# Start-up: weight loads split into an early and a later set, with zero fills reordered to let loads begin sooner

A Trainium2 kernel in raw Bass, reviewed for correctness before it was run.

## The reference

~~~python
import numpy as np
import jax
import jax.numpy as jnp
def _softmax(x, axis=-1):
    return jax.nn.softmax(x, axis=axis)
def _gelu(x):
    return jax.nn.gelu(x, approximate=True)
def _silu(x):
    return jax.nn.silu(x)
def _sigmoid(x):
    return jax.nn.sigmoid(x)
def _layernorm(x, axis=-1, eps=1e-05):
    m = jnp.mean(x, axis=axis, keepdims=True)
    v = jnp.var(x, axis=axis, keepdims=True)
    return (x - m) / jnp.sqrt(v + eps)
def _scatter_add(tgt, idx, src, axis=0):
    return tgt.at[idx].add(src)
def _segment_sum(src, seg, n):
    return jax.ops.segment_sum(src, seg, n)
kernel_name = 'mk_seq_preln_d1_jaxref_r8_ece8f1'
def setup_inputs(seed: int=0):
    np.random.seed(seed)
    _w = jnp.asarray
    def _L0_attn_setup():
        import jax, jax.numpy as jnp
        import numpy as np
        import math
        N_HEAD = 16
        V_HEAD = 32
        NOPE = 32
        ROPE_D = 64
        KEEP = 32
        EPS = 1e-06
        def _freqs(T, dim=ROPE_D, theta=10000.0):
            f = 1.0 / theta ** (jnp.arange(0, dim, 2, dtype=jnp.float32) / dim)
            t = jnp.arange(T, dtype=jnp.float32)
            a = jnp.outer(t, f)
            return (jnp.cos(a), jnp.sin(a))
        def _rope(x, cos, sin):
            S = x.shape[-2]
            c = cos[:S][None, None]
            s = sin[:S][None, None]
            x1, x2 = jnp.split(x, 2, axis=-1)
            return jnp.concatenate([x1 * c - x2 * s, x1 * s + x2 * c], axis=-1)
        def _rms(x, g, eps=EPS):
            return x * jax.lax.rsqrt(jnp.mean(x * x, axis=-1, keepdims=True) + eps) * g
        def _attn(q, k, v, causal):
            scale = 1.0 / math.sqrt(q.shape[-1])
            s = jnp.einsum('bhqd,bhkd->bhqk', q, k) * scale
            if causal:
                Tq, Tk = (s.shape[-2], s.shape[-1])
                mask = jnp.tril(jnp.ones((Tq, Tk), dtype=bool))
                s = jnp.where(mask, s, jnp.finfo(s.dtype).min)
            return jnp.einsum('bhqk,bhkd->bhqd', jax.nn.softmax(s, axis=-1), v)
        def _forward(x, w_cq, g_qnorm, w_dq_nope, w_dq_rope, w_ckv, g_kvnorm, w_dk_nope, w_dv, w_krope, w_imp, w_selk, w_selv, w_wink, w_winv, w_gate, w_proj):
            B, T, C = x.shape
            cos, sin = _freqs(T)
            nq = _rms(x @ w_cq, g_qnorm)
            q_nope = (nq @ w_dq_nope).reshape(B, T, N_HEAD, NOPE).transpose(0, 2, 1, 3)
            q_rope = (nq @ w_dq_rope).reshape(B, T, N_HEAD, ROPE_D).transpose(0, 2, 1, 3)
            q_rope = _rope(q_rope, cos, sin)
            q = jnp.concatenate([q_nope, q_rope], axis=-1)
            gate = jax.nn.softmax((x @ w_gate).mean(axis=1), axis=-1)
            ckv = _rms(x @ w_ckv, g_kvnorm)
            k_nope = (ckv @ w_dk_nope).reshape(B, T, N_HEAD, NOPE).transpose(0, 2, 1, 3)
            v1 = (ckv @ w_dv).reshape(B, T, N_HEAD, V_HEAD).transpose(0, 2, 1, 3)
            k_rope = (x @ w_krope).reshape(B, T, 1, ROPE_D).transpose(0, 2, 1, 3) / N_HEAD
            k_rope = _rope(k_rope, cos, sin)
            k1 = jnp.concatenate([k_nope, jnp.broadcast_to(k_rope, (B, N_HEAD, T, ROPE_D))], axis=-1)
            scores = (x @ w_imp)[..., 0]
            _, idx = jax.lax.top_k(scores, KEEP)
            idx = jnp.sort(idx, axis=1)
            sel = jnp.take_along_axis(x, idx[:, :, None], axis=1)
            ks = (sel @ w_selk).reshape(B, KEEP, N_HEAD, NOPE + ROPE_D).transpose(0, 2, 1, 3)
            vs = (sel @ w_selv).reshape(B, KEEP, N_HEAD, V_HEAD).transpose(0, 2, 1, 3)
            ks = jnp.concatenate([ks[..., :NOPE], _rope(ks[..., NOPE:], cos, sin)], axis=-1)
            kw = (x @ w_wink).reshape(B, T, N_HEAD, NOPE + ROPE_D).transpose(0, 2, 1, 3)
            vw = (x @ w_winv).reshape(B, T, N_HEAD, V_HEAD).transpose(0, 2, 1, 3)
            kw = jnp.concatenate([kw[..., :NOPE], _rope(kw[..., NOPE:], cos, sin)], axis=-1)
            a1 = _attn(q, k1, v1, causal=True)
            a2 = _attn(q, ks, vs, causal=False)
            a3 = _attn(q, kw, vw, causal=True)
            g = gate[:, :, None, None, None]
            out = g[:, 0] * a1 + g[:, 1] * a2 + g[:, 2] * a3
            out = out.transpose(0, 2, 1, 3).reshape(B, T, N_HEAD * V_HEAD)
            return out @ w_proj
        key = jax.random.key(seed)
        ks = jax.random.split(key, 20)
        B, T, C = (2, 128, 128)
        q_lora, kv_lora = (96, 32)
        std = 0.02
        def w(k, shape):
            return jax.random.normal(k, shape, dtype=jnp.float32) * std
        return {'x': jax.random.normal(ks[0], (B, T, C), dtype=jnp.float32), 'w_cq': w(ks[1], (C, q_lora)), 'g_qnorm': jnp.ones((q_lora,), jnp.float32), 'w_dq_nope': w(ks[2], (q_lora, N_HEAD * NOPE)), 'w_dq_rope': w(ks[3], (q_lora, N_HEAD * ROPE_D)), 'w_ckv': w(ks[4], (C, kv_lora)), 'g_kvnorm': jnp.ones((kv_lora,), jnp.float32), 'w_dk_nope': w(ks[5], (kv_lora, N_HEAD * NOPE)), 'w_dv': w(ks[6], (kv_lora, N_HEAD * V_HEAD)), 'w_krope': w(ks[7], (C, ROPE_D)), 'w_imp': w(ks[8], (C, 1)), 'w_selk': w(ks[9], (C, N_HEAD * (NOPE + ROPE_D))), 'w_selv': w(ks[10], (C, N_HEAD * V_HEAD)), 'w_wink': w(ks[11], (C, N_HEAD * (NOPE + ROPE_D))), 'w_winv': w(ks[12], (C, N_HEAD * V_HEAD)), 'w_gate': w(ks[13], (C, 3)), 'w_proj': w(ks[14], (N_HEAD * V_HEAD, C))}
    _L0_attn_in = _L0_attn_setup()
    def _L0_ffn_setup():
        import jax, jax.numpy as jnp
        import numpy as np
        B, L, D = (1, 256, 128)
        E, H, G, K = (64, 32, 64, 16)
        def _grouped_routing_scores(router_scores):
            T, En = router_scores.shape
            Tq = T // G
            budget = Tq * K
            order = jnp.argsort(-router_scores, axis=0)
            sorted_vals = jnp.take_along_axis(router_scores, order, axis=0)
            group_score = sorted_vals.reshape(Tq, G, En).sum(axis=1)
            _, top_flat = jax.lax.top_k(group_score.reshape(-1), budget)
            gmask = jnp.zeros((Tq * En,), bool).at[top_flat].set(True).reshape(Tq, En)
            mask_sorted = jnp.broadcast_to(gmask[:, None, :], (Tq, G, En)).reshape(T, En)
            mask = jnp.zeros((T, En), bool).at[order, jnp.arange(En)[None, :]].set(mask_sorted)
            fs = jnp.where(mask, router_scores, 0.0)
            return fs / (fs.sum(axis=-1, keepdims=True) + 1e-06)
        key = jax.random.key(seed)
        ks = jax.random.split(key, 6)
        s = lambda k, shape, scale: jax.random.normal(k, shape, jnp.float32) * scale
        return {'x': jax.random.normal(ks[0], (B, L, D), jnp.float32), 'Wr': s(ks[1], (D, E), D ** (-0.5)), 'br': jnp.zeros((E,), jnp.float32), 'Wup': s(ks[2], (E, D, H), D ** (-0.5)), 'bup': jnp.zeros((E, H), jnp.float32), 'Wgate': s(ks[3], (E, D, H), D ** (-0.5)), 'bgate': jnp.zeros((E, H), jnp.float32), 'Wdown': s(ks[4], (E, H, D), H ** (-0.5)), 'bdown': jnp.zeros((E, D), jnp.float32)}
    _L0_ffn_in = _L0_ffn_setup()
    _d = {'L0_attn_x': _L0_attn_in['x'], 'L0_attn_w_cq': _L0_attn_in['w_cq'], 'L0_attn_g_qnorm': _L0_attn_in['g_qnorm'], 'L0_attn_w_dq_nope': _L0_attn_in['w_dq_nope'], 'L0_attn_w_dq_rope': _L0_attn_in['w_dq_rope'], 'L0_attn_w_ckv': _L0_attn_in['w_ckv'], 'L0_attn_g_kvnorm': _L0_attn_in['g_kvnorm'], 'L0_attn_w_dk_nope': _L0_attn_in['w_dk_nope'], 'L0_attn_w_dv': _L0_attn_in['w_dv'], 'L0_attn_w_krope': _L0_attn_in['w_krope'], 'L0_attn_w_imp': _L0_attn_in['w_imp'], 'L0_attn_w_selk': _L0_attn_in['w_selk'], 'L0_attn_w_selv': _L0_attn_in['w_selv'], 'L0_attn_w_wink': _L0_attn_in['w_wink'], 'L0_attn_w_winv': _L0_attn_in['w_winv'], 'L0_attn_w_gate': _L0_attn_in['w_gate'], 'L0_attn_w_proj': _L0_attn_in['w_proj'], 'L0_ffn_Wr': _L0_ffn_in['Wr'], 'L0_ffn_br': _L0_ffn_in['br'], 'L0_ffn_Wup': _L0_ffn_in['Wup'], 'L0_ffn_bup': _L0_ffn_in['bup'], 'L0_ffn_Wgate': _L0_ffn_in['Wgate'], 'L0_ffn_bgate': _L0_ffn_in['bgate'], 'L0_ffn_Wdown': _L0_ffn_in['Wdown'], 'L0_ffn_bdown': _L0_ffn_in['bdown']}
    _x0 = _d['L0_attn_x']
    _d['L0_attn_x'] = jax.random.normal(jax.random.fold_in(jax.random.key(seed), 1), (8, 512, 128), dtype=_x0.dtype)
    del _x0
    return _d
def reference(L0_attn_x, L0_attn_w_cq, L0_attn_g_qnorm, L0_attn_w_dq_nope, L0_attn_w_dq_rope, L0_attn_w_ckv, L0_attn_g_kvnorm, L0_attn_w_dk_nope, L0_attn_w_dv, L0_attn_w_krope, L0_attn_w_imp, L0_attn_w_selk, L0_attn_w_selv, L0_attn_w_wink, L0_attn_w_winv, L0_attn_w_gate, L0_attn_w_proj, L0_ffn_Wr, L0_ffn_br, L0_ffn_Wup, L0_ffn_bup, L0_ffn_Wgate, L0_ffn_bgate, L0_ffn_Wdown, L0_ffn_bdown):
    def _L0_attn_ref(x, w_cq, g_qnorm, w_dq_nope, w_dq_rope, w_ckv, g_kvnorm, w_dk_nope, w_dv, w_krope, w_imp, w_selk, w_selv, w_wink, w_winv, w_gate, w_proj):
        import jax, jax.numpy as jnp
        import numpy as np
        import math
        N_HEAD = 16
        V_HEAD = 32
        NOPE = 32
        ROPE_D = 64
        KEEP = 32
        EPS = 1e-06
        def _freqs(T, dim=ROPE_D, theta=10000.0):
            f = 1.0 / theta ** (jnp.arange(0, dim, 2, dtype=jnp.float32) / dim)
            t = jnp.arange(T, dtype=jnp.float32)
            a = jnp.outer(t, f)
            return (jnp.cos(a), jnp.sin(a))
        def _rope(x, cos, sin):
            S = x.shape[-2]
            c = cos[:S][None, None]
            s = sin[:S][None, None]
            x1, x2 = jnp.split(x, 2, axis=-1)
            return jnp.concatenate([x1 * c - x2 * s, x1 * s + x2 * c], axis=-1)
        def _rms(x, g, eps=EPS):
            return x * jax.lax.rsqrt(jnp.mean(x * x, axis=-1, keepdims=True) + eps) * g
        def _attn(q, k, v, causal):
            scale = 1.0 / math.sqrt(q.shape[-1])
            s = jnp.einsum('bhqd,bhkd->bhqk', q, k) * scale
            if causal:
                Tq, Tk = (s.shape[-2], s.shape[-1])
                mask = jnp.tril(jnp.ones((Tq, Tk), dtype=bool))
                s = jnp.where(mask, s, jnp.finfo(s.dtype).min)
            return jnp.einsum('bhqk,bhkd->bhqd', jax.nn.softmax(s, axis=-1), v)
        def _forward(x, w_cq, g_qnorm, w_dq_nope, w_dq_rope, w_ckv, g_kvnorm, w_dk_nope, w_dv, w_krope, w_imp, w_selk, w_selv, w_wink, w_winv, w_gate, w_proj):
            B, T, C = x.shape
            cos, sin = _freqs(T)
            nq = _rms(x @ w_cq, g_qnorm)
            q_nope = (nq @ w_dq_nope).reshape(B, T, N_HEAD, NOPE).transpose(0, 2, 1, 3)
            q_rope = (nq @ w_dq_rope).reshape(B, T, N_HEAD, ROPE_D).transpose(0, 2, 1, 3)
            q_rope = _rope(q_rope, cos, sin)
            q = jnp.concatenate([q_nope, q_rope], axis=-1)
            gate = jax.nn.softmax((x @ w_gate).mean(axis=1), axis=-1)
            ckv = _rms(x @ w_ckv, g_kvnorm)
            k_nope = (ckv @ w_dk_nope).reshape(B, T, N_HEAD, NOPE).transpose(0, 2, 1, 3)
            v1 = (ckv @ w_dv).reshape(B, T, N_HEAD, V_HEAD).transpose(0, 2, 1, 3)
            k_rope = (x @ w_krope).reshape(B, T, 1, ROPE_D).transpose(0, 2, 1, 3) / N_HEAD
            k_rope = _rope(k_rope, cos, sin)
            k1 = jnp.concatenate([k_nope, jnp.broadcast_to(k_rope, (B, N_HEAD, T, ROPE_D))], axis=-1)
            scores = (x @ w_imp)[..., 0]
            _, idx = jax.lax.top_k(scores, KEEP)
            idx = jnp.sort(idx, axis=1)
            sel = jnp.take_along_axis(x, idx[:, :, None], axis=1)
            ks = (sel @ w_selk).reshape(B, KEEP, N_HEAD, NOPE + ROPE_D).transpose(0, 2, 1, 3)
            vs = (sel @ w_selv).reshape(B, KEEP, N_HEAD, V_HEAD).transpose(0, 2, 1, 3)
            ks = jnp.concatenate([ks[..., :NOPE], _rope(ks[..., NOPE:], cos, sin)], axis=-1)
            kw = (x @ w_wink).reshape(B, T, N_HEAD, NOPE + ROPE_D).transpose(0, 2, 1, 3)
            vw = (x @ w_winv).reshape(B, T, N_HEAD, V_HEAD).transpose(0, 2, 1, 3)
            kw = jnp.concatenate([kw[..., :NOPE], _rope(kw[..., NOPE:], cos, sin)], axis=-1)
            a1 = _attn(q, k1, v1, causal=True)
            a2 = _attn(q, ks, vs, causal=False)
            a3 = _attn(q, kw, vw, causal=True)
            g = gate[:, :, None, None, None]
            out = g[:, 0] * a1 + g[:, 1] * a2 + g[:, 2] * a3
            out = out.transpose(0, 2, 1, 3).reshape(B, T, N_HEAD * V_HEAD)
            return out @ w_proj
        return _forward(x, w_cq, g_qnorm, w_dq_nope, w_dq_rope, w_ckv, g_kvnorm, w_dk_nope, w_dv, w_krope, w_imp, w_selk, w_selv, w_wink, w_winv, w_gate, w_proj)
    def _L0_ffn_ref(x, Wr, br, Wup, bup, Wgate, bgate, Wdown, bdown):
        import jax, jax.numpy as jnp
        import numpy as np
        B, L, D = (1, 256, 128)
        E, H, G, K = (64, 32, 64, 16)
        def _grouped_routing_scores(router_scores):
            T, En = router_scores.shape
            Tq = T // G
            budget = Tq * K
            order = jnp.argsort(-router_scores, axis=0)
            sorted_vals = jnp.take_along_axis(router_scores, order, axis=0)
            group_score = sorted_vals.reshape(Tq, G, En).sum(axis=1)
            _, top_flat = jax.lax.top_k(group_score.reshape(-1), budget)
            gmask = jnp.zeros((Tq * En,), bool).at[top_flat].set(True).reshape(Tq, En)
            mask_sorted = jnp.broadcast_to(gmask[:, None, :], (Tq, G, En)).reshape(T, En)
            mask = jnp.zeros((T, En), bool).at[order, jnp.arange(En)[None, :]].set(mask_sorted)
            fs = jnp.where(mask, router_scores, 0.0)
            return fs / (fs.sum(axis=-1, keepdims=True) + 1e-06)
        Bx, Lx, Dx = x.shape
        xt = x.reshape(-1, Dx)
        router_scores = jax.nn.softmax(xt @ Wr + br, axis=-1)
        fs = _grouped_routing_scores(router_scores)
        up = jnp.einsum('td,edh->teh', xt, Wup) + bup
        gate = jnp.einsum('td,edh->teh', xt, Wgate) + bgate
        h = jax.nn.silu(up) * gate * fs[:, :, None]
        out = jnp.einsum('teh,ehd->td', h, Wdown) + fs @ bdown
        return out.reshape(Bx, Lx, Dx)
    x = L0_attn_x
    x = x + _L0_attn_ref(_layernorm(x, axis=-1), L0_attn_w_cq, L0_attn_g_qnorm, L0_attn_w_dq_nope, L0_attn_w_dq_rope, L0_attn_w_ckv, L0_attn_g_kvnorm, L0_attn_w_dk_nope, L0_attn_w_dv, L0_attn_w_krope, L0_attn_w_imp, L0_attn_w_selk, L0_attn_w_selv, L0_attn_w_wink, L0_attn_w_winv, L0_attn_w_gate, L0_attn_w_proj)
    x = x + _L0_ffn_ref(_layernorm(x, axis=-1), L0_ffn_Wr, L0_ffn_br, L0_ffn_Wup, L0_ffn_bup, L0_ffn_Wgate, L0_ffn_bgate, L0_ffn_Wdown, L0_ffn_bdown)
    return x
_drawn_inputs = setup_inputs
def setup_inputs(seed=0):
    import zlib
    import numpy as np
    out = dict(_drawn_inputs(seed))
    spreads = {'L0_attn_g_qnorm': (1.0, 0.6),
     'L0_attn_g_kvnorm': (1.0, 0.6),
     'L0_ffn_br': (0.0, 0.304),
     'L0_ffn_bup': (0.0, 0.441),
     'L0_ffn_bgate': (0.0, 0.452),
     'L0_ffn_bdown': (0.0, 0.268)}
    factors = {'L0_attn_w_cq': 8.0,
     'L0_attn_w_dq_nope': 8.0,
     'L0_attn_w_dq_rope': 8.0,
     'L0_attn_w_ckv': 8.0,
     'L0_attn_w_dk_nope': 8.0,
     'L0_attn_w_dv': 8.0,
     'L0_attn_w_krope': 22.874,
     'L0_attn_w_imp': 5.418,
     'L0_attn_w_selk': 8.0,
     'L0_attn_w_selv': 4.951,
     'L0_attn_w_wink': 8.0,
     'L0_attn_w_winv': 8.0,
     'L0_attn_w_gate': 8.0,
     'L0_attn_w_proj': 4.631}
    for name, (base, spread) in spreads.items():
        noise = np.random.default_rng([zlib.crc32(name.encode()), seed]).standard_normal(out[name].shape)
        drawn = base * np.exp(spread * noise) if base else spread * noise
        out[name] = jnp.asarray(drawn.astype(out[name].dtype))
    for name, factor in factors.items():
        out[name] = (out[name] * factor).astype(out[name].dtype)
    return out
~~~

## The kernel before

This version passed the check below.

Parts that the change does not touch are left out, as marked.

~~~python
from contextlib import ExitStack
import numpy as np
import concourse.bass as bass
from concourse import mybir
F32 = mybir.dt.float32
BF16 = mybir.dt.bfloat16
I32 = mybir.dt.int32
ALU = mybir.AluOpType
ACT = mybir.ActivationFunctionType
AX = mybir.AxisListType
P = 128
B, T, C = 8, 512, 128
NH, NOPE, ROPE, VD = 16, 32, 64, 32
QL, KVL, KEEP = 96, 32, 32
CAT = QL + KVL + ROPE
HD = KVL + ROPE + NOPE
KD = ROPE + NOPE
HPG = 4
NG = NH // HPG
TT = T // P
NU = HPG * TT
EXPERTS, HID, GROUP, TOPK = 64, 32, 64, 16
NTOK = B * T
HALF = NTOK // 2
NGR = HALF // GROUP
BUDGET = NTOK // GROUP * TOPK
HT = EXPERTS * HID // P
EPT = P // HID
SORT = 32
NBLK = B // 2
EPS_LN, EPS_RMS, EPS_DEN = 1e-5, 1e-6, 1e-6
MASKED = -1e30
N_P, N_S, N_T = 47, 2, 21
NARROW = NU // 2
PASSES = [(2 << i, (2 << i) >> k) for i in range(9) for k in range(1, i + 2)]
MERGE = 36
PROJ_SLOT = [0, 1, 4, 6]
ROPE_SLOT = [1, 2, 5, 7]
TURN_SLOT = [3, 5, 7, 9]
TAKEN = -3.0e38
BIG = 3.0e38
RSQRT_MAGIC = float(0x5F3759DF)
SCORE_ROUNDS = [27, 23, 19, 15, 11, 7, 3, 0]
INDEX_ROUNDS = [9, 5, 1, 0]
CAND = 15
CONST = {}
# ... lines 47 to 52 left out
NCONST = _at
# ... lines 54 to 67 left out
def build(nc, x, w_cat, w_imp, w_gate, g_q, g_kv, w_q, dqn_t, dkn_t, w_dv, w_wink, w_winv, w_selk, w_selv, w_proj,
          w_r, b_r, w_up, b_up, w_gt, b_gt, w_dn, b_dn, consts, bits, select, out):
    with ExitStack() as ctx:
        def sb(name, shape, dt=F32):
            return ctx.enter_context(nc.sbuf_tensor(name, shape, dt))
        def flag(name, per=1, base=0):
            return Flag(ctx.enter_context(nc.semaphore(name)), per, base)
        banks = ctx.enter_context(nc.psum_tensor("banks", [P, 8, 512], F32))
# ... lines 76 to 127 left out
        gate = sb("gate", [P, 3])
        qk = sb("qk", [P, 2, 2 * HPG, HD])
        ra = sb("ra", [P, 2 * HPG, ROPE])
        rb = sb("rb", [P, 2 * HPG, ROPE])
        qT = sb("qT", [P, 2, HPG, T])
        k3T = sb("k3T", [P, 2, HPG, T])
        v13 = sb("v13", [P, 2, 2, TT, HPG, VD])
        kstok = sb("kstok", [P, HPG, HD])
        ksraw = sb("ksraw", [KEEP, HPG, KD])
        ksT = sb("ksT", [P, HPG, KEEP])
# ... lines 138 to 153 left out
        x2dram = nc.dram_tensor("x2dram", (B, P, T), F32, kind="Internal").ap()
        score_dram = nc.dram_tensor("score_dram", (B, EXPERTS, T), F32, kind="Internal").ap()
        sorted_dram = nc.dram_tensor("sorted_dram", (B, EXPERTS, T), F32, kind="Internal").ap()
# ... lines 157 to 171 left out
        def turned_tile(qt):
            return pTo if qt % 2 else pTe
        dqn = pTo[:].rearrange("p a b c -> p (a b c)")[0:NOPE, 0:NH * QL]
        dkn = pTo[:].rearrange("p a b c -> p (a b c)")[0:NOPE, NH * QL:NH * (QL + KVL)]
        flat = lambda t: t.rearrange("p a b c -> p (a b c)")
        sortA = qT[:, 0].rearrange("p a b -> p (a b)")
# ... lines 178 to 188 left out
        rs = sb("rs", [P, 16])
        cand = sb("cand", [P, CAND])
        cnt = sb("cnt", [P, CAND])
        found = sb("found", [P, CAND + 1])
        x2nT = flat(pTo[:])
        hid = flat(pTe[:]).rearrange("p (n c) -> p n c", c=T)
        siluT, gateT, hT = hid[:, 0:2], hid[:, 2:4], hid[:, 4:6]
        fblk = [p2T, xnT]
        frest = [p2[:].rearrange("p a b -> p (a b)"), attT[:]]
        fpart = prob[:, 0].rearrange("p a b -> p (a b)").bitcast(BF16)[:, 0:3 * T].rearrange("p (i c) -> p i c", i=3)
        fsel = prob[0:3 * SORT, 1].rearrange("p a b -> p (a b)").bitcast(BF16)\
            .rearrange("p (s g c) -> p s g c", s=2, g=EXPERTS // SORT)
        yout = [xn, sq]
        yrec = sb("yrec", [P, 2, TT])
        def K(name, rows=slice(0, P)):
            a, b = CONST[name]
            return cst[rows, a:b]
        ident = K("ident")
        ld_x, ld_w, ld_e = flag("ld_x"), flag("ld_w"), flag("ld_e")
        cast_done, zero_done = flag("cast_done"), flag("zero_done")
        pe_abs, act_abs, gq_ready = flag("pe_abs"), flag("act_abs"), flag("gq_ready")
        dve_p = flag("dve_p", N_P)
        xn_ready, pe_xnT, act_xnT = flag("xn_ready"), flag("pe_xnT"), flag("act_xnT")
        pe_cat, act_cat = flag("pe_cat", 2), flag("act_cat", 2)
        k1_ab, k1_ready = flag("k1_ab"), flag("k1_ready")
        roots_ready, nq_ready, k1_summed = flag("roots_ready"), flag("nq_ready"), flag("k1_summed")
        pe_nq, act_nq, pe_k1, act_k1, k1T_ready = (flag("pe_nq"), flag("act_nq"), flag("pe_k1"), flag("act_k1"),
                                                   flag("k1T_ready"))
        pe_imp, imp_read, key_row, pe_key, sel_ready = (flag("pe_imp"), flag("imp_read"), flag("key_row"),
                                                        flag("pe_key"), flag("sel_ready"))
        pe_selT, selT_ready = flag("pe_selT"), flag("selT_ready")
        xsb_ready, gl_ready, act_gl, gates_ready = (flag("xsb_ready"), flag("gl_ready"), flag("act_gl"),
                                                    flag("gates_ready"))
        dve_s = flag("dve_s", N_S)
        pe_q, act_q, pe_k, act_k = flag("pe_q", TT), flag("act_q", TT), flag("pe_k", TT), flag("act_k", TT)
        rope_ab, rope_sum = flag("rope_ab", TT), flag("rope_sum", TT)
        pe_tq, act_tq, pe_tk, act_tk = flag("pe_tq", TT), flag("act_tq", TT), flag("pe_tk", TT), flag("act_tk", TT)
# ... lines 226 to 238 left out
        x2_ready, pe_x2T, act_x2T, spilled = flag("x2_ready"), flag("pe_x2T"), flag("act_x2T"), flag("spilled", 16)
        lg_read = flag("lg_read")
        pe_lg, lg_ready, act_lg, probs_ready = flag("pe_lg"), flag("lg_ready"), flag("act_lg"), flag("probs_ready")
        pe_runs, act_runs, presorted = flag("pe_runs"), flag("act_runs"), flag("presorted", len(PASSES), base=1)
        joined = flag("joined")
        score_kept, runs_kept, ld_runs = flag("score_kept", 16, base=16), flag("runs_kept", 16, base=16), flag("ld_runs")
        dve_r = flag("dve_r")
        cnt_ready, pe_cnt = flag("cnt_ready"), flag("pe_cnt")
        above_ready, above_counted, routed_ready = flag("above_ready"), flag("above_counted"), flag("routed_ready")
        fblk_ready, fpart_ready, fsplit, placed = (flag("fblk_ready", 2), flag("fpart_ready", 2), flag("fsplit", 8),
                                                   flag("placed", 2 * 6 * 16))
        pe_up, act_up, pe_gt, pe_f, gate_mul, h_ready, pe_dn = (
            flag("pe_up", 2 * HT), flag("act_up", 2 * HT), flag("pe_gt", 2 * HT), flag("pe_f", 2 * HT),
            flag("gate_mul", 2 * HT, base=1), flag("h_ready", 2 * HT), flag("pe_dn", 2 * HT, base=1))
        dve_e = flag("dve_e", 4)
        y_scaled, y_ready, stored = flag("y_scaled", 2, base=1), flag("y_ready", 2), flag("stored", 32, base=16)
        block = ctx.enter_context(nc.Block())
        loads = [
            (cst[:], consts), (cbits[:], bits), (wcat[:], w_cat), (wimp[:], w_imp), (wgate[:], w_gate),
            (gq[:, 0:1], g_q), (k1s[0:KVL, :], g_kv), (dqn, dqn_t), (dkn, dkn_t),
            (wq.rearrange("p (h d) -> p h d", h=NH)[:, :, KVL:HD], w_q),
            (wdv, w_dv), (wink, w_wink), (winv, w_winv), (wselk, w_selk), (wselv, w_selv),
            (wproj.rearrange("p (g c) -> p g c", g=NG), w_proj.rearrange("(g p) c -> p g c", p=P)),
            (wr[:], w_r), (brb[:], b_r.partition_broadcast(P)),
            (bup[:], b_up), (bgt[:], b_gt), (bdn[0:EXPERTS, 0, :], b_dn), (bdn[EXPERTS:P, 1, :], b_dn),
        ]
        loads_experts = [(wup, w_up), (wgt, w_gt), (selw[0:3 * SORT], select),
                         (wdn.rearrange("p (m c) -> p m c", m=HT), w_dn.rearrange("(m p) c -> p m c", p=P))]
        @block.sync
        def _(sp):
            sp.sem_inc(stored.sem, stored.base)
            tokens = x.rearrange("(n p) c -> p n c", p=P)
            sp.dma_start(xres[:, 0:TT], tokens[:, 0:TT]).then_inc(ld_x.sem, 16)
            sp.wait_ge(zero_done.sem, 5)
            for dst, src in loads:
                sp.dma_start(dst, src).then_inc(ld_w.sem, 16)
            sp.dma_start(xres[:, TT:], tokens[:, TT:]).then_inc(ld_x.sem, 16)
            def spill(tb):
                sp.wait_ge(act_x2T.sem, act_x2T.at(tb, 1))
                sp.dma_start(x2dram[tb], attT[:]).then_inc(spilled.sem, 16)
            sp.sem_inc(runs_kept.sem, runs_kept.base)
            sp.sem_inc(score_kept.sem, score_kept.base)
            with sp.Fori(1, B) as b:
                tb = b - 1
                spill(tb)
                sp.wait_ge(act_runs.sem, act_runs.at(tb, 1))
                sp.dma_start(score_dram[tb], probT[:]).then_inc(score_kept.sem, 16)
                sp.wait_ge(presorted.sem, presorted.at(tb, len(PASSES)))
                sp.dma_start(sorted_dram[tb], runs[1][:]).then_inc(runs_kept.sem, 16)
            sp.wait_ge(score_kept.sem, 16 * (B - 1) + score_kept.base)
            sp.wait_ge(runs_kept.sem, 16 * (B - 1) + runs_kept.base)
            sp.wait_ge(x_done.sem, B * NG)
            for kept, dst in ((score_dram, score), (sorted_dram, sortA)):
                for half, n in ((0, NBLK), (1, NBLK - 1)):
                    sp.dma_start(dst[half * EXPERTS:(half + 1) * EXPERTS, 0:n * T].rearrange("e (b c) -> e b c", c=T),
                                 kept[half * NBLK:half * NBLK + n].rearrange("b e c -> e b c"))\
                        .then_inc(ld_runs.sem, 16)
            spill(B - 1)
            sp.wait_ge(spilled.sem, 16 * B)
            sp.dma_start(x2nT.rearrange("p (b c) -> p b c", b=B), x2dram.rearrange("b p c -> p b c"))\
                .then_inc(ld_e.sem, 16)
            for dst, src in loads_experts:
                sp.dma_start(dst, src).then_inc(ld_e.sem, 16)
            def place(jj, half):
                for i in range(3):
                    if i < 2:
                        sp.wait_ge(fsplit.sem, fsplit.at(jj, half * 4 + 2 * i + 1))
                    else:
                        sp.wait_ge(fpart_ready.sem, fpart_ready.at(jj, half + 1))
                    for e in range(EXPERTS // SORT):
                        a = half * EXPERTS + e * SORT
                        sp.dma_start(fsel[i * SORT:(i + 1) * SORT, half, e], fpart[a:a + SORT, i])\
                            .then_inc(placed.sem, 16)
            def block_of(jj, last):
                for half in range(2):
                    if half == 0:
                        place(jj, 1)
                    elif not last:
                        place(jj + 1, 0)
                    sp.wait_ge(y_ready.sem, y_ready.at(jj, half + 1))
                    sp.dma_start(out.rearrange("(b t p) c -> b p t c", t=TT, p=P)[half * NBLK + jj],
                                 yout[half][:]).then_inc(stored.sem, 16)
            place(0, 0)
            with sp.Fori(0, NBLK - 1) as jj:
                block_of(jj, False)
            block_of(NBLK - 1, True)
            sp.wait_ge(stored.sem, 16 * B + stored.base)
        @block.gpsimd
        def _(pool):
            pool.memset(k1[:], 0.0).then_inc(zero_done.sem, 1)
            pool.memset(qk[:], 0.0).then_inc(zero_done.sem, 1)
            pool.memset(kstok[:], 0.0).then_inc(zero_done.sem, 1)
            pool.memset(k1s[:], 1.0 / NH).then_inc(zero_done.sem, 1)
            pool.memset(bdn[:], 0.0).then_inc(zero_done.sem, 1)
            def normalise(it, u):
                pool.wait_ge(rec_ready.sem, rec_ready.at(it, u + 1))
                p = probs(u)
                pool.tensor_tensor(p, p, rec[:, u % 2].unsqueeze(2).to_broadcast([P, 2, span(u)]), ALU.mult)\
                    .then_inc(normed.sem, 1)
            def sum_heads(S, t):
                pool.wait_ge(rope_ab.sem, rope_ab.at(S, t + 1))
                pool.tensor_tensor(qk[:, t % 2, :, KVL:KVL + ROPE], ra[:], rb[:], ALU.add).then_inc(rope_sum.sem, 1)
            def sum_selected(S):
                pool.wait_ge(ks_ab.sem, ks_ab.at(S, 1))
                pool.tensor_tensor(kstok[0:KEEP, :, KVL:KVL + ROPE], ra[0:KEEP, 0:HPG], rb[0:KEEP, 0:HPG], ALU.add)\
                    .then_inc(ks_sum.sem, 1)
            def latents(pb):
                pool.wait_ge(roots_ready.sem, roots_ready.at(pb, 1))
                pool.tensor_tensor(pc[:, :, 0:QL], pc[:, :, 0:QL], st[:, 28:32].unsqueeze(2).to_broadcast([P, TT, QL]),
                                   ALU.mult).then_inc(nq_ready.sem, 1)
                pool.tensor_tensor(k1[:, :, 0:KVL], pc[:, :, QL:QL + KVL],
                                   st[:, 32:36].unsqueeze(2).to_broadcast([P, TT, KVL]), ALU.mult)\
                    .then_inc(k1_ready.sem, 1)
            def sum_shared(pb):
                pool.wait_ge(k1_ab.sem, k1_ab.at(pb, 1))
                pool.tensor_tensor(k1[:, :, KVL:KVL + ROPE], ra[:, 0:TT], rb[:, 0:TT], ALU.add)\
                    .then_inc(k1_summed.sem, 1)
            def normalise_selected(S):
                pool.wait_ge(n2_ready.sem, n2_ready.at(S, 1))
                pool.tensor_tensor(p2[:], p2[:], n2[:, 2].unsqueeze(2).to_broadcast([P, TT * HPG, KEEP]), ALU.mult)\
                    .then_inc(p2_ready.sem, 1)
            def group(b, g, first, last):
# ... lines 361 to 384 left out
            for g in range(NG):
                group(0, g, True, False)
            with pool.Fori(1, B - 1) as b:
                for g in range(NG):
                    group(b, g, False, False)
# ... lines 390 to 392 left out
            def block_rows(jj, half):
                if half == 0:
                    pool.wait_ge(pe_dn.sem, pe_dn.at(jj, 0 - HT))
                else:
                    pool.wait_ge(pe_dn.sem, pe_dn.at(jj, 0))
                pool.tensor_copy(fblk[half][:], routed[:, bass.ds(jj * T, T)]).then_inc(fblk_ready.sem, 1)
            def block_of(jj, last):
                for half in range(2):
                    if half == 0:
                        block_rows(jj, 1)
                    elif not last:
                        block_rows(jj + 1, 0)
                    pool.wait_ge(y_scaled.sem, y_scaled.at(jj, half + 1))
                    pool.tensor_tensor(yout[half][:].rearrange("p t c -> p (t c)"),
                                       yout[half][:].rearrange("p t c -> p (t c)"),
                                       xres[:, bass.ds((half * NBLK + jj) * TT, TT), :].rearrange("p t c -> p (t c)"),
                                       ALU.add).then_inc(y_ready.sem, 1)
            pool.wait_ge(routed_ready.sem, 1)
            pool.tensor_copy(fblk[0][:], routed[:, 0:T]).then_inc(fblk_ready.sem, 1)
            pool.wait_ge(routed_ready.sem, 2)
            with pool.Fori(0, NBLK - 1) as jj:
                block_of(jj, False)
            block_of(NBLK - 1, True)
        @block.scalar
        def _(act):
            act.wait_ge(ld_w.sem, 16 * len(loads))
            act.wait_ge(pe_abs.sem, 1)
            act.activation(wq.rearrange("p (h d) -> p h d", h=NH)[:, :, 0:KVL],
                           bank(0)[0:QL, :].rearrange("p (h d) -> p h d", h=NH), ACT.Copy).then_inc(act_abs.sem, 1)
            side = bank(7)
            def xnT_out(pb):
                act.wait_ge(pe_xnT.sem, pe_xnT.at(pb, 1))
                act.activation(xnT[:], bank(3), ACT.Copy).then_inc(act_xnT.sem, 1)
            def cat_out(pb, i):
                act.wait_ge(pe_cat.sem, pe_cat.at(pb, i + 1))
                src = side if i else bank(3)
                if i:
                    act.activation(gl[:, 0:3], src[:, 2 * CAT:2 * CAT + 3], ACT.Copy)
                act.activation(pc[:, 2 * i:2 * i + 2].rearrange("p t c -> p (t c)"), src[:, 0:2 * CAT], ACT.Copy)\
                    .then_inc(act_cat.sem, 1)
            def nq_out(pb):
                if isinstance(pb, int) and pb == 0:
                    act.wait_ge(gq_ready.sem, 1)
                act.wait_ge(pe_nq.sem, pe_nq.at(pb, 1))
                act.activation(nqT[:], side[0:QL, :], ACT.Copy, scale=gq[:, 1:2]).then_inc(act_nq.sem, 1)
            def k1_out(pb):
                act.wait_ge(pe_k1.sem, pe_k1.at(pb, 1))
                act.activation(k1n[:], side, ACT.Copy, scale=k1s[:]).then_inc(act_k1.sem, 1)
            def imp_out(pb):
                act.wait_ge(k1_ab.sem, k1_ab.at(pb, 1))
# ... lines 443 to 451 left out
            def q_out(S, t):
                act.wait_ge(pe_q.sem, pe_q.at(S, t + 1))
                act.activation(qk[:, t % 2, 0:HPG].rearrange("p h d -> p (h d)"), bank(1), ACT.Copy)\
                    .then_inc(act_q.sem, 1)
            def k_out(S, t):
                act.wait_ge(pe_k.sem, pe_k.at(S, t + 1))
                act.activation(qk[:, t % 2, HPG:, KVL:HD],
                               side[:, 0:HPG * KD].rearrange("p (h d) -> p h d", h=HPG), ACT.Copy)\
                    .then_inc(act_k.sem, 1)
# ... lines 461 to 478 left out
            def sel_out(S):
                act.wait_ge(pe_sel.sem, pe_sel.at(S, 1))
                act.activation(ksraw[:].rearrange("p h d -> p (h d)"), side[0:KEEP, 0:HPG * KD], ACT.Copy)
                act.activation(kstok[0:KEEP, :, KVL + ROPE:HD],
                               side[0:KEEP, 0:HPG * KD].rearrange("p (h d) -> p h d", h=HPG)[:, :, ROPE:KD],
                               ACT.Copy).then_inc(act_sel.sem, 1)
# ... lines 485 to 515 left out
            def runs_out(tb, final=False):
                act.wait_ge(pe_runs.sem, pe_runs.at(tb, 1))
                act.wait_ge(presorted.sem, presorted.at(tb, 0))
                act.wait_ge(score_kept.sem, score_kept.at(tb, 0))
                for dst in [probT[:]] + [score[EXPERTS:P, (NBLK - 1) * T:]] * final:
                    dst = dst.rearrange("e (i s c) -> e i s c", s=2, c=P)
                    for s in range(2):
                        src = bank(3)[s * EXPERTS:(s + 1) * EXPERTS, 0:2 * P]
                        act.activation(dst[:, :, s], src.rearrange("e (i c) -> e i c", c=P), ACT.Copy)
                ins = act.activation(parts[0][:], bank(3)[:, 0:2 * P], ACT.Copy)
                ins.then_inc(act_runs.sem, 1)
# ... lines 527 to 578 left out
                            if u == 9:
                                cat_out(b + 1, 1)
                            if u == 12:
                                gate_exp(b + 1)
                        if g == 0 and not first and u == 15:
                            router_exp(b - 1)
                        if g == 1 and not first and u == 1:
                            runs_out(b - 1)
                    if u == 3 and not (first and g == 0):
                        att_out(it - 1, b - 1 if g == 1 and not first else None)
            xnT_out(0)
            cat_out(0, 0)
            cat_out(0, 1)
            gate_exp(0)
            imp_out(0)
            nq_out(0)
            k1_out(0)
            shared_keys(0)
            q_out(0, 0)
            k_out(0, 0)
            for t in range(TT):
                if t < TT - 1:
                    q_out(0, t + 1)
                    k_out(0, t + 1)
                tq_out(0, t, 0)
                tk_out(0, t, 0)
            v3_out(0, 0, 0)
            v1_out(0, 0)
            sel_out(0)
            ksT_out(0)
            s2T_out(0)
            selected_exp(0)
            t2_out(0)
            for g in range(NG):
                group(0, g, True, False)
            with act.Fori(1, B - 1) as b:
                for g in range(NG):
# ... lines 616 to 635 left out
        def _(pe):
            pe.sem_inc(pe_dn.sem, pe_dn.base)
            pe.wait_ge(ld_w.sem, 16 * len(loads))
            pe.wait_ge(cast_done.sem, 2)
            for h in range(NH):
                mm = pe.matmul(bank(0)[0:QL, h * KVL:(h + 1) * KVL], dqn[:, h * QL:(h + 1) * QL],
                               dkn[:, h * KVL:(h + 1) * KVL], start=True, stop=True)
            mm.then_inc(pe_abs.sem, 1)
            pe.wait_ge(act_abs.sem, 1)
            side, side_b, side_c = bank(7), bank(1), bank(3)
            def tile(t):
                return slice(t * P, (t + 1) * P)
            def xnT_in(pb):
                pe.wait_ge(xn_ready.sem, xn_ready.at(pb, 1))
                for t in range(TT):
                    mm = pe.transpose(side_c[:, tile(t)], xn[:, t], ident)
                mm.then_inc(pe_xnT.sem, 1)
            def cat_in(pb, i):
                dst = side if i else side_c
                for t in range(2):
                    mm = pe.matmul(dst[:, t * CAT:(t + 1) * CAT], xnT[:, tile(2 * i + t)], wcat[:],
                                   start=True, stop=True)
                if i:
                    pe.wait_ge(xsb_ready.sem, xsb_ready.at(pb, 1))
                    mm = pe.matmul(dst[:, 2 * CAT:2 * CAT + 3], xsb[:], wgate[:], start=True, stop=True)
                mm.then_inc(pe_cat.sem, 1)
            def imp_in(pb):
                pe.matmul(side[0:1, :], wimp[:], xnT[:], start=True, stop=True).then_inc(pe_imp.sem, 1)
            def nq_in(pb):
                pe.wait_ge(nq_ready.sem, nq_ready.at(pb, 1))
                for t in range(TT):
                    mm = pe.transpose(side[0:QL, tile(t)], pc[:, t, 0:QL], ident)
                mm.then_inc(pe_nq.sem, 1)
            def k1_in(pb):
                pe.wait_ge(k1_ready.sem, k1_ready.at(pb, 1))
                for t in range(TT):
                    mm = pe.transpose(side[:, tile(t)], k1[:, t], ident)
                mm.then_inc(pe_k1.sem, 1)
            def key_in(pb):
                pe.wait_ge(key_row.sem, key_row.at(pb, 1))
                for t in range(TT):
                    mm = pe.matmul(side_c[:, t:t + 1], row_a[:, tile(t)], K("ones", slice(0, 1))[:, 0:1],
                                   start=True, stop=True)
                mm.then_inc(pe_key.sem, 1)
# ... lines 680 to 684 left out
            def q_in(S, t, gn, batch):
                if gn == 0 and t == 0:
                    pe.wait_ge(act_nq.sem, act_nq.at(batch, 1))
                pe.matmul(side_b, nqT[:, tile(t)], wq[:, gn * HPG * HD:(gn + 1) * HPG * HD], start=True, stop=True)\
                    .then_inc(pe_q.sem, 1)
            def k_in(S, t, gn):
# ... lines 691 to 713 left out
            def sel_in(S, gn, batch):
# ... lines 715 to 717 left out
                pe.matmul(side[:, HPG * KD:], selT[:].rearrange("p h k -> p (h k)"),
                          wselv[:, gn * HPG * VD:(gn + 1) * HPG * VD], start=True, stop=True).then_inc(pe_sel.sem, 1)
            def ksT_in(S):
                pe.wait_ge(ks_sum.sem, ks_sum.at(S, 1))
# ... lines 722 to 953 left out
                        if u == 5:
                            pe.wait_ge(x_done.sem, x_done.at(it - 1, 1))
                            key_in(b + 1)
                        if u == 6:
                            selT_in(b + 1)
            xnT_in(0)
            pe.wait_ge(act_xnT.sem, act_xnT.at(0, 1))
            cat_in(0, 0)
            pe.wait_ge(act_cat.sem, act_cat.at(0, 1))
            cat_in(0, 1)
            pe.wait_ge(act_cat.sem, act_cat.at(0, 2))
            imp_in(0)
            pe.wait_ge(imp_read.sem, imp_read.at(0, 1))
            nq_in(0)
            pe.wait_ge(act_nq.sem, act_nq.at(0, 1))
            k1_in(0)
            pe.wait_ge(act_k1.sem, act_k1.at(0, 1))
            q_in(0, 0, 0, 0)
            k_in(0, 0, 0)
            pe.wait_ge(act_q.sem, act_q.at(0, 1))
            q_in(0, 1, 0, 0)
            pe.wait_ge(act_k.sem, act_k.at(0, 1))
            k_in(0, 1, 0)
            pe.wait_ge(act_q.sem, act_q.at(0, 2))
            tq_in(0, 0)
            pe.wait_ge(act_k.sem, act_k.at(0, 2))
            tk_in(0, 0)
            for t in range(1, TT):
                if t < TT - 1:
                    pe.wait_ge(act_tq.sem, act_tq.at(0, t))
                    q_in(0, t + 1, 0, 0)
                    pe.wait_ge(act_tk.sem, act_tk.at(0, t))
                    k_in(0, t + 1, 0)
                    pe.wait_ge(act_q.sem, act_q.at(0, t + 2))
                    tq_in(0, t)
                    pe.wait_ge(act_k.sem, act_k.at(0, t + 2))
                    tk_in(0, t)
# ... lines 991 to 1023 left out
            runs_in(B - 1)
            for n in range(len(SCORE_ROUNDS) + 1 + len(INDEX_ROUNDS)):
                width = 1 if n == len(SCORE_ROUNDS) else CAND
                pe.wait_ge(cnt_ready.sem, n + 1)
                pe.matmul(bank(4)[:, 0:width], K("ones"), cnt[:, 0:width], start=True, stop=True).then_inc(pe_cnt.sem, 1)
# ... lines 1029 to 1034 left out
            pe.matmul(bank(5)[:, 0:1], K("pair"), cabove[:], start=True, stop=True).then_inc(pe_cnt.sem, 1)
            pe.wait_ge(ld_e.sem, 16 * (len(loads_experts) + 1))
            def up(jj, n):
                half, m = divmod(n, HT)
# ... lines 1039 to 1053 left out
            def down(jj, n):
                half, m = divmod(n, HT)
                if m == 0:
# ... lines 1057 to 1061 left out
                    for t in range(TT):
                        pe.matmul(bank(6)[:, t * C:(t + 1) * C], fblk[half][:, t * P:(t + 1) * P], bdn[:, half],
                                  start=(t == 0), stop=False, skip_group_check=True)
                pe.wait_ge(h_ready.sem, h_ready.at(jj, n + 1))
# ... lines 1066 to 1082 left out
        def _(dve):
            dve.wait_ge(ld_w.sem, 16 * len(loads))
            dve.tensor_copy(identb[:], ident).then_inc(cast_done.sem, 1)
            dve.tensor_copy(maskb[:], K("mask")).then_inc(cast_done.sem, 1)
            dve.memset(carrier[:], 0.0)
            dve.tensor_scalar(gq[:, 1:2], gq[:, 0:1], float(KD) ** -0.5, None, ALU.mult).then_inc(gq_ready.sem, 1)
            for f in (gate_mul, y_scaled, presorted):
                dve.sem_inc(f.sem, f.base)
            dve.wait_ge(ld_x.sem, 16)
            side = bank(7)
            def rsqrt(step, v, y, t, parts=(0, 1)):
# ... lines 1094 to 1119 left out
            def rope(src, cosine, sine, a, b_):
                H = ROPE // 2
# ... lines 1122 to 1180 left out
            def rope_heads(S, t):
# ... lines 1182 to 1185 left out
                sn = table("ropeS")[:, t:t + 1].to_broadcast([P, 2 * HPG, ROPE])
                rope(qk[:, t % 2, :, KVL:KVL + ROPE], cs, sn, ra[:], rb[:]).then_inc(rope_ab.sem, 1)
            def vsd_out(S):
                dve.wait_ge(act_sel.sem, act_sel.at(S, 1))
# ... lines 1190 to 1239 left out
            def router_logits(step, tb):
                dve.wait_ge(pe_lg.sem, pe_lg.at(tb, 1))
                dve.tensor_tensor(lg, side[:, 0:TT * EXPERTS].rearrange("p (t e) -> p t e", t=TT),
                                  brb[:].unsqueeze(1).to_broadcast([P, TT, EXPERTS]), ALU.add).then_inc(lg_read.sem, 1)
                dve.wait_ge(lg_read.sem, lg_read.at(tb, 1))
                step(dve.tensor_reduce(st[:, 44:48], lg, AX.X, ALU.max))
# ... lines 1246 to 1268 left out
            def group(b, g, first, last, chains):
                it = b * NG + g
                S = it + 1
# ... lines 1272 to 1357 left out
            for t in range(TT):
                if t == 0:
                    dve.wait_ge(k1_ready.sem, k1_ready.at(0, 1))
                rope_heads(0, t)
            dve.wait_ge(imp_read.sem, imp_read.at(0, 1))
            for _ in range(KEEP // 8):
                top_round(step)
            ranks(step, 0)
            one_hot(step, 0)
            selT_out(0)
            step.close()
            vsd_out(0)
            rope_selected(0)
            step = Chain(dve, dve_s, 0)
            selected_shift(step, 0)
            selected_sum(step, 0)
            step.close()
            dve.wait_ge(ld_x.sem, 32)
            chains = {}
            for g in range(NG):
                group(0, g, True, False, chains)
            with dve.Fori(1, B - 1) as b:
                for g in range(NG):
                    group(b, g, False, False, chains)
            for g in range(NG):
                group(B - 1, g, False, True, chains)
            it = B * NG - 1
            one_over(it, NU - 1)
            turned_out(it, NU - 2)
            turned_out(it, NU - 1)
            add_share(it, B - 1)
            step = Chain(dve, dve_t, B - 1)
            dve.wait_ge(x_done.sem, x_done.at(it, 1))
            for k in range(6):
                norm(step, rows_of(B - 1), k, x2_ready)
            router_logits(step, B - 1)
            router_probs(step, B - 1)
            step.close()
            for k in range(len(PASSES)):
                presort(B - 1, k)
            dve.wait_ge(spilled.sem, 16 * B)
            step = Chain(dve, dve_r, 0)
            dve.wait_ge(ld_runs.sem, 4 * 16)
            dve.wait_ge(presorted.sem, presorted.at(B - 1, len(PASSES)))
            step(dve.tensor_copy(sortA[EXPERTS:P, (NBLK - 1) * T:], runs[1][:]))
            bufs = [sortA, sortB]
            src, dst = sortA, 1
            size = 2 * T
            while size <= HALF:
                step(compare(dve, src, bufs[dst], size, size // 2))
                src, dst = bufs[dst], 1 - dst
                src, dst = halvings(dve, step, src, dst, bufs, size // 2)
                size *= 2
            other = routed
            step(dve.tensor_copy(other[0:EXPERTS, :], src[EXPERTS:P, :]))
            step(dve.tensor_copy(other[EXPERTS:P, :], src[0:EXPERTS, :]))
            dve.tensor_tensor(bufs[dst][0:EXPERTS, :], src[0:EXPERTS, :], other[0:EXPERTS, ::-1], ALU.max)
            step(dve.tensor_tensor(bufs[dst][EXPERTS:P, :], src[EXPERTS:P, :], other[EXPERTS:P, ::-1], ALU.min))
            src, dst = bufs[dst], 1 - dst
            src, dst = halvings(dve, step, src, dst, bufs, HALF)
            srt = src.rearrange("p (g k) -> p g k", k=GROUP)
            step(dve.tensor_reduce(gsum[:], srt, AX.X, ALU.add))
            step(dve.tensor_copy(glast[:], srt[:, :, GROUP - 1]))
            step(dve.memset(found[:], 0.0))
            n = 0
            for r in range(len(SCORE_ROUNDS)):
                step(dve.tensor_tensor(cand[:].bitcast(I32), cbits[:, r * CAND:(r + 1) * CAND],
                                       found[:, CAND:CAND + 1].bitcast(I32).to_broadcast([P, CAND]), ALU.bitwise_or))
                step(dve.tensor_tensor(gcmp[:], gsum[:].unsqueeze(1).to_broadcast([P, CAND, NGR]),
# ... lines 1427 to 1444 left out
            step(dve.memset(found[:], 0.0))
            for r in range(len(INDEX_ROUNDS)):
                a = CONST["irnd"][0] + r * CAND
                step(dve.tensor_scalar(cand[:], cst[:, a:a + CAND], found[:, CAND:CAND + 1], None, ALU.add))
                step(dve.tensor_tensor(gcmp[:], gkey[:].unsqueeze(1).to_broadcast([P, CAND, NGR]),
                                       cand[:].unsqueeze(2).to_broadcast([P, CAND, NGR]), ALU.is_lt))
# ... lines 1451 to 1542 left out
def presorts(g, u):
    return {0: [0] * NU,
            1: [0, 0, 1, 3, 3, 1, 3, 1, 1, 1, 1, 1, 1, 1, 1, 1],
            2: [1, 0, 0, 2, 2, 0, 3, 1, 1, 2, 0, 0, 0, 0, 0, 0],
            3: [1, 1, 1, 1, 0, 0, 2, 1, 1, 1, 1, 1, 1, 1, 0, 0]}[g][u]
def compare(dve, src, dst, size, d):
    k = size if 2 * d == size else 2 * d
    a = src.rearrange("p (n k) -> p n k", k=k)
# ... lines 1551 to 1555 left out
    return dve.tensor_tensor(o[:, :, d:2 * d], lo, hi, ALU.min)
def halvings(dve, step, src, dst, bufs, size):
    d = size // 2
    while d >= 1:
# ... lines 1560 to 1563 left out
def constants():
# ... lines 1565 to 1569 left out
    parts = {
# ... lines 1571 to 1575 left out
        "count": np.tile(np.arange(1, KEEP + 1), (P, 1)),
# ... lines 1577 to 1581 left out
        "irnd": np.tile(np.concatenate([np.arange(1, CAND + 1) << s for s in INDEX_ROUNDS]), (P, 1)),
# ... lines 1583 to 1586 left out
    bits = np.tile(np.concatenate([np.arange(1, CAND + 1) << s for s in SCORE_ROUNDS]), (P, 1)).astype(np.int32)
# ... lines 1588 to 1590 left out
def kernel(**inputs):
# ... lines 1592 to 1595 left out
    A = lambda n: w["L0_attn_" + n]
    F = lambda n: w["L0_ffn_" + n]
# ... lines 1598 to 1619 left out
    for name, a in arrays.items():
        a = np.ascontiguousarray(a)
        sent["in_" + name] = a
        args.append(nc.dram_tensor("in_" + name, a.shape, mybir.dt.from_np(a.dtype), kind="ExternalInput").ap())
    out = nc.dram_tensor("out_x", (NTOK, C), F32, kind="ExternalOutput").ap()
# ... lines 1625 to 1628 left out
~~~

## The change

The kernel used to hold every engine until all 22 weight and constant loads had landed, and it held the loads until five zero fills were done. This version loads first only what the opening projections need and lets the rest arrive on a second semaphore, `ld_later`, while the prelude runs. The two fills that lie under load destinations go first, so the sync engine waits for two fills instead of five. ACT waits for the remaining fills, and ACT, PE and DVE wait for the later weights, before they first use them.

~~~diff
--- before.py
+++ after.py
@@ -203,9 +203,9 @@
         def K(name, rows=slice(0, P)):
             a, b = CONST[name]
             return cst[rows, a:b]
         ident = K("ident")
-        ld_x, ld_w, ld_e = flag("ld_x"), flag("ld_w"), flag("ld_e")
+        ld_x, ld_w, ld_later, ld_e = flag("ld_x"), flag("ld_w"), flag("ld_later"), flag("ld_e")
         cast_done, zero_done = flag("cast_done"), flag("zero_done")
         pe_abs, act_abs, gq_ready = flag("pe_abs"), flag("act_abs"), flag("gq_ready")
         dve_p = flag("dve_p", N_P)
         xn_ready, pe_xnT, act_xnT = flag("xn_ready"), flag("pe_xnT"), flag("act_xnT")
@@ -253,14 +253,15 @@
         dve_e = flag("dve_e", 4)
         y_scaled, y_ready, stored = flag("y_scaled", 2, base=1), flag("y_ready", 2), flag("stored", 32, base=16)
         block = ctx.enter_context(nc.Block())
         loads = [
-            (cst[:], consts), (cbits[:], bits), (wcat[:], w_cat), (wimp[:], w_imp), (wgate[:], w_gate),
-            (gq[:, 0:1], g_q), (k1s[0:KVL, :], g_kv), (dqn, dqn_t), (dkn, dkn_t),
-            (wq.rearrange("p (h d) -> p h d", h=NH)[:, :, KVL:HD], w_q),
-            (wdv, w_dv), (wink, w_wink), (winv, w_winv), (wselk, w_selk), (wselv, w_selv),
+            (cst[:], consts), (wcat[:], w_cat), (wgate[:], w_gate), (dqn, dqn_t), (dkn, dkn_t), (wimp[:], w_imp),
+            (wq.rearrange("p (h d) -> p h d", h=NH)[:, :, KVL:HD], w_q), (gq[:, 0:1], g_q), (k1s[0:KVL, :], g_kv),
+        ]
+        loads_later = [
+            (wink, w_wink), (winv, w_winv), (wdv, w_dv), (wselk, w_selk), (wselv, w_selv),
             (wproj.rearrange("p (g c) -> p g c", g=NG), w_proj.rearrange("(g p) c -> p g c", p=P)),
-            (wr[:], w_r), (brb[:], b_r.partition_broadcast(P)),
+            (wr[:], w_r), (brb[:], b_r.partition_broadcast(P)), (cbits[:], bits),
             (bup[:], b_up), (bgt[:], b_gt), (bdn[0:EXPERTS, 0, :], b_dn), (bdn[EXPERTS:P, 1, :], b_dn),
         ]
         loads_experts = [(wup, w_up), (wgt, w_gt), (selw[0:3 * SORT], select),
                          (wdn.rearrange("p (m c) -> p m c", m=HT), w_dn.rearrange("(m p) c -> p m c", p=P))]
@@ -268,11 +269,13 @@
         def _(sp):
             sp.sem_inc(stored.sem, stored.base)
             tokens = x.rearrange("(n p) c -> p n c", p=P)
             sp.dma_start(xres[:, 0:TT], tokens[:, 0:TT]).then_inc(ld_x.sem, 16)
-            sp.wait_ge(zero_done.sem, 5)
+            sp.wait_ge(zero_done.sem, 2)
             for dst, src in loads:
                 sp.dma_start(dst, src).then_inc(ld_w.sem, 16)
+            for dst, src in loads_later:
+                sp.dma_start(dst, src).then_inc(ld_later.sem, 16)
             sp.dma_start(xres[:, TT:], tokens[:, TT:]).then_inc(ld_x.sem, 16)
             def spill(tb):
                 sp.wait_ge(act_x2T.sem, act_x2T.at(tb, 1))
                 sp.dma_start(x2dram[tb], attT[:]).then_inc(spilled.sem, 16)
@@ -324,13 +327,10 @@
             block_of(NBLK - 1, True)
             sp.wait_ge(stored.sem, 16 * B + stored.base)
         @block.gpsimd
         def _(pool):
-            pool.memset(k1[:], 0.0).then_inc(zero_done.sem, 1)
-            pool.memset(qk[:], 0.0).then_inc(zero_done.sem, 1)
-            pool.memset(kstok[:], 0.0).then_inc(zero_done.sem, 1)
-            pool.memset(k1s[:], 1.0 / NH).then_inc(zero_done.sem, 1)
-            pool.memset(bdn[:], 0.0).then_inc(zero_done.sem, 1)
+            for tile, value in ((k1s, 1.0 / NH), (bdn, 0.0), (k1, 0.0), (qk, 0.0), (kstok, 0.0)):
+                pool.memset(tile[:], value).then_inc(zero_done.sem, 1)
             def normalise(it, u):
                 pool.wait_ge(rec_ready.sem, rec_ready.at(it, u + 1))
                 p = probs(u)
                 pool.tensor_tensor(p, p, rec[:, u % 2].unsqueeze(2).to_broadcast([P, 2, span(u)]), ALU.mult)\
@@ -415,8 +415,9 @@
             block_of(NBLK - 1, True)
         @block.scalar
         def _(act):
             act.wait_ge(ld_w.sem, 16 * len(loads))
+            act.wait_ge(zero_done.sem, 5)
             act.wait_ge(pe_abs.sem, 1)
             act.activation(wq.rearrange("p (h d) -> p h d", h=NH)[:, :, 0:KVL],
                            bank(0)[0:QL, :].rearrange("p (h d) -> p h d", h=NH), ACT.Copy).then_inc(act_abs.sem, 1)
             side = bank(7)
@@ -593,8 +594,9 @@
             imp_out(0)
             nq_out(0)
             k1_out(0)
             shared_keys(0)
+            act.wait_ge(ld_later.sem, 16 * len(loads_later))
             q_out(0, 0)
             k_out(0, 0)
             for t in range(TT):
                 if t < TT - 1:
@@ -968,8 +970,9 @@
             pe.wait_ge(act_nq.sem, act_nq.at(0, 1))
             k1_in(0)
             pe.wait_ge(act_k1.sem, act_k1.at(0, 1))
             q_in(0, 0, 0, 0)
+            pe.wait_ge(ld_later.sem, 16 * len(loads_later))
             k_in(0, 0, 0)
             pe.wait_ge(act_q.sem, act_q.at(0, 1))
             q_in(0, 1, 0, 0)
             pe.wait_ge(act_k.sem, act_k.at(0, 1))
@@ -1372,8 +1375,9 @@
             selected_shift(step, 0)
             selected_sum(step, 0)
             step.close()
             dve.wait_ge(ld_x.sem, 32)
+            dve.wait_ge(ld_later.sem, 16 * len(loads_later))
             chains = {}
             for g in range(NG):
                 group(0, g, True, False, chains)
             with dve.Fori(1, B - 1) as b:
~~~

## The check

The check is the build for the chip, then a run in the instruction-level simulator with its race detector on. The run must end, and the outputs must be finite and agree with the reference within bounds. The ways it can end:

A. it passes
B. a data race: two accesses to the same memory (SBUF, PSUM or DRAM) that nothing orders, a PSUM bank conflict among them
C. a semaphore race: a wait that different increments can meet, or an increment or clear that is not ordered with a wait and can change what the wait sees
D. deadlock or hang: instructions wait on each other for ever, whether the build finds the cycle, the simulator stops, or the run times out
E. NaN or inf turns up in an output or on the way
F. wrong values: finite, but they differ from the reference by more than the check allows
G. a read of memory that was never written or still holds another tile's data, or an access out of bounds
H. the build refuses the kernel: no space, an operand or instruction that the hardware rules do not allow, or a check of the builder such as low-precision accumulation
I. the chip stops the program with an error

## The review, before the run

**Load counts.** `loads` now holds 9 entries and `loads_later` 13, together the original 22, with none dropped or duplicated. Every wait uses `16 * len(...)`, so the totals are 144 on `ld_w` and 208 on `ld_later`. Each semaphore is awaited only at its full count, so a partial DMA count cannot release a reader.

**Zero fills against loads.** Only `k1s` and `bdn` are both filled and loaded. They are the first two of the reordered fills, and Pool increments in program order, so `sp.wait_ge(zero_done.sem, 2)` covers exactly those two. The later increments 3 to 5 cannot satisfy that wait early.

**Fills no longer covered by `ld_w`.** These are `k1`, `qk` and `kstok`, and ACT now waits `zero_done >= 5` before any work.
- `qk`: first touched by ACT in `q_out`, after that wait. DVE, Pool and PE reach it through `act_q`, `act_k` and `rope_ab`.
- `k1`: Pool writes it in `latents` after `roots_ready`. That follows DVE's use of `pc`, which follows ACT's `cat_out`. PE transposes it after `k1_ready`, so its untouched zero columns are ordered too.
- `kstok`: ACT writes it in `sel_out`, Pool after `ks_ab`, and PE reads after `ks_sum`. All of these are downstream of ACT.

**PE use of weights.** Before its new wait PE uses `dqn`, `dkn`, `ident`, `wcat`, `wgate`, `wimp` and `wq`, all in the early set. The first later weight is `wink` in `k_in(0, 0, 0)`, directly after the wait. `wdv`, `winv`, `wselk`, `wselv`, `wproj`, `wr` and `bdn` follow in program order.

**ACT use.** `xnT_out` through `shared_keys(0)` read only `gq`, `k1s` and PSUM among the shown operands. `gq` and `k1s` are early. `bup` is needed only in the experts, after the wait.

**DVE use.** The prelude reads `cst` and `gq`, and its rope tables and counts come from `cst`. `brb` appears in `router_logits` inside groups, and `cbits` in the final search, both after DVE's new wait. The elided `rsqrt` and ranking bodies deserve the least trust: a read of `cbits` there would now race. Its one shown use is the final score search, and its shown contents are score candidates, so this is unlikely.

**Aliases.** Several weights are views of shared storage. The prelude now overlaps the later loads, but in the old version it ran after them. Any prelude write onto those bytes would already have destroyed weights needed later, so such an overlap cannot exist. The expert loads into reused storage come after `x_done`, which is downstream of DVE's and PE's `ld_later` waits.

**Deadlock.** Sync issues both load lists after the two fills with no other wait between them. The new waits on ACT, PE and DVE therefore depend only on Pool fills and DMAs, and no cycle arises. All of them stand outside the loops.

**`ld_x`.** The threshold of 16, with a second DMA on the same semaphore, is as before. The second DMA is still issued after all the loads.

**Names, space and numerics.** `tile` in the Pool function is local, and PE's `tile()` is a separate local. One extra semaphore is added. The visible flags come to roughly 85, and the elided lines should not use up the semaphores. No arithmetic, shape or PSUM bank assignment changes.

A 90%, B 4%, C 1.5%, D 1%, E 0.5%, F 1%, G 1%, H 0.9%, I 0.1%.

Forecast: A.

## The result

The version passed the check.

## Which parts matter

Each of these was run through the same check:

- the change without its part at lines 272 to 332 (from `sp.wait_ge(zero_done.sem, 5)`) of the kernel before: deadlocked ("DeadlockException: Deadlock detected! / simulate(): machine quiescent with 32 timeline(s) still parked — deadlock: /   core 0 I-1046: parked on SemWait { wait: SyncWait { sync_type: semaphore, id: 102, ant_name: Some("ld_later"), wait_mode: sem_ge_imm, wait_value: Some(208), wait_reg: None }, receive_overhead_ns: 4 }")
- the change without its part at lines 419 to 419 (from `act.wait_ge(pe_abs.sem, 1)`) of the kernel before: failed with a data race ("RaceCondition: Single-core race (core 0) / WRITE(k1) without proper synchronization with prior op WRITE(k1) which is Pool instruction #7, but this WRITE is only synchronized with Pool instructions through #6. / Prior Instruction I-212 :  PL Memset out=[dt.float32@k1_set:[[512, 128], [1, 512]]] mode=Const constant=0  update:S[zero_done]++1")
- the change without its part at lines 972 to 1376 (from `k_in(0, 0, 0)`) of the kernel before: failed with a data race ("RaceCondition: Single-core race (core 0) / READ(wide) without proper synchronization with prior op WRITE(wide) that updates ld_later to 16, but this READ only waited on ld_later >= 0. The prior op is SDMA packets on HWDGE queue of SP (qSPDynamicHW) engines 0,1,2,3,4,5,6,7,8,9,10,11,12,13,14,15 (#10 on engine 0). / Prior Instruction I-64 :  SP DMACopy out=[dt.float32@wide_set+2048:[[7168, 128], [1, 1536]]] in=[dt.float32@in_w_wink_set:[[1536, 128], [1, 1536]]] queue=qSPDynamicHW mode=Copy oob_is_err=True cce_op=AluOpType.bypass single_packet=False ant_dge")

## Why

The change replaces one barrier with several narrower ones. It holds because the readers of the moved data are ordered after a full-count wait, on their own engine or through another's.

**The two fills under load destinations.** `k1s` and `bdn` are both filled by Pool and loaded by SP. The new loop order `((k1s, 1.0 / NH), (bdn, 0.0), (k1, 0.0), ...)` puts them first, so `sp.wait_ge(zero_done.sem, 2)` means exactly those two fills. With the old order, the first two increments would come from `k1` and `qk`. A wait for 2 would then let the `g_kv` and `b_dn` loads run beside their fills. That slip was not run.

**The other three fills.** Formerly every weight reader came after all five fills, because SP waited for 5. Now `act.wait_ge(zero_done.sem, 5)` carries `k1`, `qk` and `kstok`. The run without that part failed with a race between a write to `k1` and Pool's memset of it, instruction #7. The write was "only synchronized with Pool instructions through #6". If the fills are consecutive, #6 is the `bdn` fill, which is the point that SP's wait for 2 passes on through the loads. The message does not name the second writer. The writers of `k1` that are shown are Pool's own, in `latents` and `sum_shared`. They come after `roots_ready` and `k1_ab`, so ACT's wait apparently reaches them by way of `act_cat` and DVE; the DVE lines between are left out.

**The later weights on PE.** PE's first use of a late weight is apparently `wink` in `k_in(0, 0, 0)`, whose body is left out, and `pe.wait_ge(ld_later.sem, 16 * len(loads_later))` stands directly before it. `q_in(0, 0, 0, 0)` just above reads `wq`, which is in the early list. The run without the PE and DVE waits failed on a read of `wide` against the `w_wink` load, with "this READ only waited on ld_later >= 0". The message does not name the reader. ACT's own wait was still present there, and it does not order PE's first `k_in`. Moving PE's wait below `k_in` would bring back the same unordered read; that was not run.

**Counts.** Nine early loads give 144 and thirteen later ones give 208. The deadlock message shows 208 as the awaited value of `ld_later`. In that run SP's code had no loop over `loads_later`, so after its `loads` loop nothing raised the semaphore. PE before `k_in`, ACT before `q_out` and DVE before its groups each wait for 208, which SP never supplies. Every shown wait on `ld_w` and `ld_later` is for the full sum, so no subset of the loads can meet it.

**Deadlock in the full version.** SP waits only for two Pool fills and then issues both lists. Pool's fills wait for nothing, so the new waits close no cycle.

**Not settled.** No run removes ACT's `ld_later` wait alone, or DVE's alone, so whether either is needed is not shown. PE's wait may already order some of their uses through other flags. The deadlocked run dropped SP's lines and Pool's reordering together, so it tests neither the wait for 2 nor the new fill order. No run shows how much time was gained.

## On a chip

The DMA page of the Trainium skill warns that when two DMAs in flight share a semaphore, early increments of the second can fill the first one's count. Here `dve.wait_ge(ld_x.sem, 16)` stands behind DVE's full-count wait on `ld_w`, whose loads follow the first `ld_x` load on the same queue, so the first load's count has likely landed by then, as it had before the change. Nothing shown measures the start-up time on a chip.

## The review in hindsight

The forecast of A was right. Two steps decided it. The first was finding the earliest use of a late weight: "The first later weight is `wink` in `k_in(0, 0, 0)`, directly after the wait." The run without the PE and DVE waits failed on exactly that load.

The second was following the fills that SP no longer covers. The review traced `k1` from ACT through `cat_out` and `roots_ready` to Pool's `latents`, and the run without ACT's wait raced on `k1`. The deadlock message confirms the count of 208.

One point was treated lightly. "The threshold of 16, with a second DMA on the same semaphore, is as before" is true and enough for this check, but it does not say that the pattern is sound on a chip.

## What to carry to other kernels

When one load barrier is split in two, list what else the old barrier ordered. Here it also ordered Pool's fills, and dropping the replacement wait for them raced on `k1` although no load touches that buffer. Then find, per engine, the first use of each moved load and put a full-count wait directly before it; here a wait on another engine did not cover the read that raced with the `w_wink` load. When a wait names a partial count of fills, check that the fills are issued in an order that makes the count mean the right ones.
